# A change to a kernel

A Trainium2 kernel in raw Bass. Each change is traced through the code before it is run; then its result is given, and at the end why.

## The inputs

From the reference program:

~~~python
kernel_name = 'mk_conv_seq_d2_conv_nhwc512_r4_3c9ce2'
~~~

The reference program's inputs, by name, type and shape:

~~~text
x: float32 [4, 32, 32, 128]
L0_conv_attn_mask: float32 [16, 64, 64]
L0_conv_norm1_g: float32 [128]
L0_conv_norm1_b: float32 [128]
L0_conv_qkv_w: float32 [384, 128]
L0_conv_qkv_b: float32 [384]
L0_conv_proj_w: float32 [128, 128]
L0_conv_proj_b: float32 [128]
L0_conv_norm2_g: float32 [128]
L0_conv_norm2_b: float32 [128]
L0_conv_fc1_w: float32 [1024, 128]
L0_conv_fc1_b: float32 [1024]
L0_conv_fc2_w: float32 [128, 512]
L0_conv_fc2_b: float32 [128]
L1_conv_Wq: float32 [128, 16]
L1_conv_bq: float32 [16]
L1_conv_Wk: float32 [128, 16]
L1_conv_bk: float32 [16]
L1_conv_Wv: float32 [128, 128]
L1_conv_bv: float32 [128]
L1_conv_gamma: float32 [1]
~~~

## The kernel

This version passes the check below. Parts that the changes do not touch are left out, as marked.

~~~python
from contextlib import ExitStack
import concourse.bass as bass
import numpy as np
from concourse import mybir
F32 = mybir.dt.float32
F16 = mybir.dt.float16
BF16 = mybir.dt.bfloat16
ALU = mybir.AluOpType
ACT = mybir.ActivationFunctionType
AX = mybir.AxisListType
B, H, W, DIM = 4, 32, 32, 128
WIN, SHIFT = 8, 4
HEADS, HD = 16, 8
NWIN = (H // WIN) * (W // WIN)
WTOK = WIN * WIN
WPAIRS = NWIN // 2
PAIRS = WPAIRS * B
TOK = B * H * W
CHUNK = 512
CHUNKS = TOK // CHUNK
TPC = CHUNK // 128
HIDDEN = 4 * DIM
HBLK = HIDDEN // 128
SPLIT = HBLK - 1
CQK = DIM // 8
NB = H * W
BT = NB // 128
EPS = 1e-5
WSCALE = 64.0
MSCALE = 256.0
VSCALE = 16.0
ROWS = 32
HP = HEADS // 2
MAXROW = 3 * HD
BUFS = 4
def at(start, size):
    return bass.ds(start, size)
def build(nc, t):
    ctx = ExitStack()
    with ctx:
        def sb(name, shape, dt=F32):
            return ctx.enter_context(nc.sbuf_tensor(name, shape, dt))
        def sem(name):
            return ctx.enter_context(nc.semaphore(name))
# ... lines 45 to 54 left out
        ident = sb("ident", [128, 128])
# ... lines 56 to 62 left out
        fc1_w16 = sb("fc1_w16", [128, 2, 2 * HIDDEN], F16)
        fc1_b = sb("fc1_b", [128, 2 * HBLK])
        fc1_bias = sb("fc1_bias", [128, 2 * HBLK])
# ... lines 66 to 77 stand in the diff
        x_all = sb("x_all", [128, PAIRS, DIM])
        a_all = sb("a_all", [128, PAIRS, 2, HP, HD])
        ah = sb("ah", [128, 2, TPC, 128], F16)
# ... lines 81 to 83 left out
        x1 = sb("x1", [128, 2, TPC, DIM])
# ... lines 85 to 94 left out
        until_mlp = ExitStack()
# ... lines 96 to 103 stand in the diff
        ps = ctx.enter_context(nc.psum_tensor("ps", [128, 8, 512], F32))
# ... lines 105 to 112 left out
        x_loaded = [sem(f"x_loaded{c}") for c in range(CHUNKS)]
# ... lines 114 to 135 left out
        fc1_w_lo = sem("fc1_w_lo")
# ... lines 137 to 143 stand in the diff
        ln_norm = sem("ln_norm")
        ln_hi = sem("ln_hi")
# ... lines 146 to 152 stand in the diff
        r_done = sem("r_done")
# ... lines 154 to 163 left out
        q2_ready = sem("q2_ready")
        st_done = sem("st_done")
        exp_done = sem("exp_done")
        phi_done = sem("phi_done")
        plo_done = sem("plo_done")
        pv_done = sem("pv_done")
        rec_done = sem("rec_done")
        norm_done = sem("norm_done")
        def wait(eng, s, value):
            if not isinstance(value, int) or value > 0:
                eng.wait_ge(s, value)
# ... lines 175 to 195 left out
        h_done = sem("h_done")
# ... lines 197 to 203 stand in the diff
        GATE_BANK, UP_BANK = (1, 2), (3, 6)
        FIRST_BANK, FIRST_CHUNK = 4, 3
# ... lines 206 to 211 left out
        def in_range(c, lag):
            return not isinstance(c, int) or 0 <= c - lag < CHUNKS
        def mlp_pool(pool):
# ... lines 215 to 223 left out
            def low_of_a(c, u):
                pool.wait_ge(a_hi, c + 1)
                wait(pool, a_turned, c - 1)
                pool.tensor_tensor(al[:, u].rearrange("p t d -> p (t d)"),
                                   a_all[:, at(c * TPC, TPC)].rearrange("p t e h d -> p (t e h d)"),
                                   ah[:, u].rearrange("p t d -> p (t d)"), ALU.subtract).then_inc(a_lo, 1)
            def residual(c, u):
                pool.wait_ge(rest_loaded, REST_LOADS)
                wait(pool, x1_ready, c - 1)
                pool.tensor_tensor(xb[:, u], x_all[:, at(c * TPC, TPC)],
                                   proj_b[:].unsqueeze(1).broadcast_to([128, TPC, DIM]), ALU.add).then_inc(xb_ready, 1)
            def low_of_h(b, k):
# ... lines 236 to 241 stand in the diff
                if isinstance(c, int) and c == 1:
                    low_of_a(2, 0)
                if in_range(c, 1):
# ... lines 245 to 250 left out
                if in_range(c, -1):
                    residual(c + 1, 1 - u)
                if in_range(c, -2):
# ... lines 254 to 259 stand in the diff
                if left == 5:
                    residual(0, 0)
                if left == 4:
                    pool.wait_ge(fc1_w_hi, 1)
                    pool.tensor_tensor(fc1_w16[:, 1, :], w_scaled[:], fc1_w16[:, 0, :], ALU.subtract).then_inc(fc1_w_lo, 1)
# ... lines 265 to 268 left out
                if left == 0:
                    pool.wait_ge(fc2_w_hi, 1)
                    pool.tensor_tensor(fc2_w16[:, 1], fc2_ws[:, 0:SPLIT], fc2_w16[:, 0], ALU.subtract).then_inc(fc2_w_lo, 1)
# ... lines 272 to 280 left out
        def mlp_pe(pe):
            def fc1(b, v, k):
                if k == 0:
                    pe.wait_ge(l2_ready, b + 1)
                for block_, bank, done, used in ((HBLK + k, GATE_BANK[k % 2], gate_done, silu_done),
                                                 (k, UP_BANK[k % 2], up_done, h_done)):
                    wait(pe, used, b * HBLK + k - 1)
# ... lines 288 to 291 left out
            def fc2(b, k):
                if k == 0:
# ... lines 294 to 307 stand in the diff
                for k in range(TPC):
                    for n, (xs, ws) in enumerate(((0, 0), (0, 1), (1, 0))):
                        last = pe.matmul(ps[:, PRJ_BANK, 128 * k:128 * k + 128], a_t[:, u, k, xs, :],
                                         proj_w16[:, ws, :], start=(k == 0 and n == 0), stop=(n == 2),
                                         skip_group_check=True)
                last.then_inc(prj_done, 1)
# ... lines 314 to 318 left out
            def turn_a(c, u):
                out = ps[:, at_bank(c), :].bitcast(F16).rearrange("p (t s q) -> p t s q", t=TPC, s=2)
                for s, src in enumerate((ah, al)):
                    for k in range(TPC):
                        for e in range(2):
                            for r in range(2):
                                rows = slice(64 * r, 64 * r + 64)
# ... lines 326 to 331 stand in the diff
                for k in range(TPC):
                    last = pe.transpose(ps[:, YT_BANK, 128 * k:128 * k + 128], yn[:, u, 128 * k:128 * k + 128], ident[:])
                last.then_inc(l2_turned, 1)
            def first_batch(c, slot):
                if c == FIRST_CHUNK and slot in (0, 2):
                    h = slot // 2
                    pe.wait_ge(x2_done, h + 1)
# ... lines 339 to 341 left out
                if tile is not None:
# ... lines 343 to 346 left out
                    cols = slice(128 * n, 128 * n + 128)
                    left, right = ((xr[0:64, 0, cols], yr[0:64, 0, 0:512]),
                                   (yr[64:128, 0, cols], xr[64:128, 0, 512:1024]))[half]
                    pe.matmul(ps[:, FIRST_BANK, :], left, right, start=True, stop=True).then_inc(half_done, 1)
                if c == CHUNKS:
# ... lines 352 to 354 left out
                    if slot == 1:
                        pe.wait_ge(l2_ready, CHUNKS)
# ... lines 357 to 362 left out
            def body(c, u):
                v = 1 - u
                if in_range(c, 0):
                    project(c, u)
                if in_range(c, 1):
# ... lines 368 to 373 stand in the diff
                if in_range(c, 1):
                    fc1(c - 1, v, HBLK - 1)
                if in_range(c, -1):
                    turn_a(c + 1, v)
                first_batch(c, 3)
                if in_range(c, 1):
                    fc2(c - 1, 0)
                    first_batch(c, 4)
                    fc2(c - 1, SPLIT)
                    fc2(c - 1, 1)
                if in_range(c, 0):
# ... lines 385 to 397 stand in the diff
                    pe.wait_ge(qt_ready, PAIRS)
                    pe.wait_ge(proj_w_lo, 1)
                    project(0, 0)
                if left == 3:
                    bias()
                if left == 2:
# ... lines 404 to 406 left out
                    pe.wait_ge(mlo_done, PAIRS)
                    turn_y(0, 0)
                if left == 1:
                    pe.wait_ge(exp_done, PAIRS)
                    pe.wait_ge(fc1_w_lo, 1)
                    fc1(0, 0, 0)
            def bias():
                pe.wait_ge(rest_loaded, REST_LOADS)
                pe.wait_ge(at_ready, 1)
                for k in range(2 * HBLK):
# ... lines 417 to 423 stand in the diff
                dve.wait_ge(silu_done, b * HBLK + k + 1)
                wait(dve, h_used, b * HBLK)
                dve.scalar_tensor_tensor(out=hid[:, k, :], in0=ps[:, UP_BANK[k % 2], :],
                                         scalar=fc1_bias[:, k:k + 1], in1=sg[:, k % 2, :], op0=ALU.add,
                                         op1=ALU.mult).then_inc(h_done, 1)
# ... lines 429 to 435 stand in the diff
                dve.wait_ge(x1_ready, c + 1)
                wait(dve, l2_rstd, c - 1)
# ... lines 438 to 443 stand in the diff
                for k in range(TPC):
# ... lines 445 to 475 left out
            def first_batch(c, slot):
# ... lines 477 to 486 left out
                if c == CHUNKS:
# ... lines 488 to 490 left out
                        maxima_turned(dve, 0, FIRST_BANK)
# ... lines 492 to 497 stand in the diff
                    hidden(c - 1, 0)
                if in_range(c, 0):
# ... lines 500 to 521 left out
            def early(left):
# ... lines 523 to 534 left out
            def bias():
# ... lines 536 to 543 left out
        def mlp_act(act):
            def gate(b, k):
                act.wait_ge(gate_done, b * HBLK + k + 1)
                wait(act, h_done, b * HBLK + k - 1)
                act.activation(sg[:, k % 2, :], ps[:, GATE_BANK[k % 2], :], ACT.Silu,
                               bias=fc1_bias[:, HBLK + k:HBLK + k + 1], scale=1.0 / WSCALE).then_inc(silu_done, 1)
            def high_of_h(b, k):
                act.wait_ge(h_done, b * HBLK + k + 1)
                wait(act, h_used, b * HBLK)
                act.activation(hh[:, k, :], hid[:, k, :], ACT.Copy).then_inc(hh_done, 1)
            def high_of_a(c, u):
                act.wait_ge(norm_done, min(c * TPC + TPC, PAIRS) if isinstance(c, int) else PAIRS)
                wait(act, a_turned, c - 1)
                wait(act, a_lo, c - 1)
                act.activation(ah[:, u].rearrange("p t d -> p (t d)"),
                               a_all[:, at(c * TPC, TPC)].rearrange("p t e h d -> p (t e h d)"), ACT.Copy)\
                    .then_inc(a_hi, 1)
# ... lines 561 to 566 stand in the diff
                        act.wait_ge(pads_set, PADS + 2)
                    high_rows(act, 0, slot // 2)
                if c == CHUNKS:
                    if slot < 2:
                        high_rows(act, 1, slot)
                    if slot == 3:
                        act.activation(warm4[:], gbv[:, 0:1], ACT.Exp)
# ... lines 574 to 585 stand in the diff
                    gate(c - 1, 1)
# ... lines 587 to 599 left out
            def early(left):
                if left == 5:
                    act.wait_ge(fc1_w_scaled, 1)
                    act.activation(fc1_w16[:, 0, :], w_scaled[:], ACT.Copy).then_inc(fc1_w_hi, 1)
                if left == 2:
                    high_of_y(0, 0)
                if left == 1:
                    act.wait_ge(fc1_b_ready, 2)
                    act.activation(warm2[:], fc1_bias[:, 0:1], ACT.Silu)
                    act.activation(fc2_ws[:].rearrange("p k d -> p (k d)"), fc2_w[:].rearrange("p k d -> p (k d)"),
                                   ACT.Copy, scale=WSCALE).then_inc(fc2_w_scaled, 1)
# ... lines 611 to 618 stand in the diff
                if left == 4:
                    high_of_a(1, 1)
            def weights():
                act.wait_ge(rest_loaded, REST_LOADS)
# ... lines 623 to 629 stand in the diff
            stats = tmp("stats", [128, CHUNKS, TPC, 6])
            mv = tmp("mv", [128, CHUNKS, TPC, 2])
            veps = tmp("veps", [128, CHUNKS, TPC])
# ... lines 633 to 644 left out
            p_hi = tmp("p_hi", [128, 2, HEADS, WTOK], F16)
            p_lo = tmp("p_lo", [128, 2, HEADS, WTOK], F16)
            rec = tmp("rec", [128, 2, HP, 2])
# ... lines 648 to 654 stand in the diff
            FIRST, LAST = -2, PAIRS + 2
            LOOP_FROM, LOOP_TO = 12, PAIRS - 4
            LN_BANK = (PV_BANK, ST_BANK) + (T1_BANK,) * (CHUNKS - 2)
# ... lines 658 to 679 left out
            def valid(n, lag):
                return not isinstance(n, int) or 0 <= n - lag < PAIRS
# ... lines 682 to 704 left out
            def pe_pairs(pe):
# ... lines 706 to 723 left out
                def project(out, i, cols):
                    for n, (xs, ws) in enumerate(((0, 0), (0, 1), (1, 0))):
                        pe.matmul(out, xn_all[:, at(i, 1), xs, :].rearrange("p a q -> p (a q)"),
                                  qkv_w16[:, ws, cols], start=(n == 0), stop=False, skip_group_check=True)
                    return pe.matmul(out, sel33[:], qkv_b16[:, cols], start=False, stop=True,
                                     skip_group_check=True)
# ... lines 730 to 735 left out
                def scores(queries, keys, w, parts):
                    masked(S_BANK, w, 0, parts)
                    for c in range(4):
                        for e in range(2):
                            rows = slice(64 * e, 64 * e + 64)
# ... lines 741 to 745 left out
                def scores_turned(keys, queries, w, parts):
                    masked(ST_BANK, w, 1, parts)
                    for h in range(HEADS):
                        for e in range(2):
                            rows = slice(64 * e, 64 * e + 64)
# ... lines 751 to 759 left out
                def body(n, it, w, parts):
                    r = w % BUFS
                    u = r % 2
                    v = 1 - u
# ... lines 764 to 770 stand in the diff
                                  stop=True).then_inc(mask_summed, 1)
# ... lines 772 to 788 left out
                    if valid(n, 1):
                        wait(pe, q2_ready, n)
# ... lines 791 to 793 left out
                        scores_turned(k_t[:, (r - 1) % BUFS], q_t2[:, v], (w - 1) % WPAIRS, parts).then_inc(st_done, 1)
                    if valid(n, 3):
                        wait(pe, plo_done, n - 2)
                        wait(pe, norm_done, n - 3)
                        for hp in range(HP):
# ... lines 799 to 811 stand in the diff
                        turn(t2_ps, q_rows[:, r]).then_inc(t2_done, 1)
# ... lines 813 to 821 left out
            def _(dve):
# ... lines 823 to 866 left out
                def body(n, it, w):
# ... lines 868 to 870 left out
                    if valid(n, -2):
# ... lines 872 to 877 left out
                        last.then_inc(rope_done, 1)
# ... lines 879 to 884 left out
                    if valid(n, -1):
                        dve.wait_ge(t1_done, n + 2)
# ... lines 887 to 899 stand in the diff
                        dve.tensor_reduce(mx_ps, ps[:, S_BANK:S_BANK + 2, :].rearrange("p b (h k) -> p (b h) k", h=8),
# ... lines 901 to 904 left out
                        dve.tensor_scalar(hi, mx_ps, -1.0 / MSCALE, None, ALU.mult).then_inc(mhi_done, 1)
                        dve.wait_ge(mhi_done, n + 1)
                        dve.scalar_tensor_tensor(out=lo, in0=mx_ps, scalar=-1.0 / MSCALE, in1=hi,
                                                 op0=ALU.mult, op1=ALU.subtract).then_inc(mlo_done, 1)
# ... lines 909 to 913 left out
                    if valid(n, 3):
# ... lines 915 to 918 left out
                        for r in range(2):
                            rows = slice(64 * r, 64 * r + 64)
# ... lines 921 to 927 left out
            def _(act):
# ... lines 929 to 936 left out
                def copy(out, in_):
                    return act.activation(out, in_, ACT.Copy)
# ... lines 939 to 958 left out
                copy(qkv_w16[:, 0, :], w_scaled[:, 0:3 * DIM]).then_inc(qkv_w_hi, 1)
                ln_hi_of(0)
                ln_norm_of(1)
                def body(n, it, w):
# ... lines 963 to 965 left out
# ... lines 966 to 971 stand in the diff
                        wait(act, t1_done, n + 1)
                        copy(k_rows[:, u].rearrange("p h (r d) -> p h r d", d=HD)[:, :, 0:3:2, :],
                             rot[:, u, 1].unsqueeze(2).broadcast_to([128, HEADS, 2, HD])).then_inc(hi_done, 1)
                    if at_step(n, -2):
                        ln_hi_of(1)
                    if at_step(n, -1):
                        act.wait_ge(qt_ready, 1)
                        act.wait_ge(keys_set, 1)
                        for j in (2, 3):
                            rows = slice(ROWS * j, ROWS * j + ROWS)
                            act.dma_start(k_t[rows, 0, j], qk_t[rows, 0, 1]).then_inc(kz_ready[0], 16)
# ... lines 983 to 985 left out
                    if at_step(n, 0):
                        ln_norm_of(3)
                        act.wait_ge(attn_loaded, 16 * len(ATTN))
                        act.activation(proj_ws[:], proj_w[:], ACT.Copy, scale=WSCALE).then_inc(proj_w_scaled, 1)
                        act.wait_ge(proj_w_scaled, 1)
                        copy(proj_w16[:, 0, :], proj_ws[:]).then_inc(proj_w_hi, 1)
# ... lines 992 to 998 left out
                    if valid(n, 0):
# ... lines 1000 to 1012 stand in the diff
                        mlp_act(act)[3]()
# ... lines 1014 to 1017 left out
# ... lines 1018 to 1024 stand in the diff
                        pool.wait_ge(v_set, k)
                    pool.memset(part, value).then_inc(v_set, 1)
# ... lines 1027 to 1029 left out
                def ln_rstd_of(c):
                    pool.wait_ge(ln_stats, 2 * c + 2)
                    pool.tensor_tensor(veps[:, c, :], mv[:, c, :, 1], ln_const[:, 1, :], ALU.add).then_inc(ln_pool, 1)
                    pool.tensor_tensor(nmean[:, c, :], mv[:, c, :, 0], ln_const[:, 2, :], ALU.mult).then_inc(ln_pool, 1)
# ... lines 1034 to 1043 left out
                def body(n, it, w):
# ... lines 1045 to 1091 left out
        x2_all = sb("x2_all", [128, TOK])
        sg = sb("sg", [128, 2, CHUNK])
        hid = sb("hid", [128, HBLK, CHUNK])
        hh = sb("hh", [128, SPLIT, CHUNK], F16)
        hl = sb("hl", [128, SPLIT, CHUNK], F16)
# ... lines 1097 to 1102 left out
        y_ready = [sem(f"y_ready{k}") for k in range(3)]
# ... lines 1104 to 1111 stand in the diff
        mh_ready = sem("mh_ready")
        mt_done = sem("mt_done")
        mrow_ready = sem("mrow_ready")
# ... lines 1115 to 1129 left out
        PADS = 8
        gbv = sb("gbv", [128, DIM])
# ... lines 1132 to 1136 left out
        mrows = sb("mrows", [128, 2, NB], F16)
        mx = sb("mx4", [128, TILES])
        mxh = sb("mxh", [128, BT, 2])
# ... lines 1140 to 1146 stand in the diff
        pv4 = ps[:, PV4:PV4 + 3, 0:3 * (DIM + 4)].rearrange("p k (n d) -> p k n d", n=3)
# ... lines 1148 to 1157 left out
        def tokens(b, first, count):
            return x2_all[:, b * NB + first:b * NB + first + count]
# ... lines 1160 to 1169 left out
        def turn_maxima(pe, b, bank):
            pe.wait_ge(mh_ready, b * BT + BT)
            out = ps[:, bank, :].bitcast(F16)
            for n in range(BT):
                last = pe.transpose(out[:, 128 * n:128 * n + 128], mh[:, b % 2, n, :], ident16[:])
# ... lines 1175 to 1181 stand in the diff
            dve.wait_ge(fg_hi, count)
            if b == 3:
                dve.wait_ge(st4_done, BT)
            dve.scalar_tensor_tensor(out=xr[:, b % 3, 512 * h:512 * h + 512], in0=ps[:, fg_bank(b, h), :],
                                     scalar=fg_b[:, 0:1], in1=fgh[:, count % 2, :], op0=ALU.add,
                                     op1=ALU.subtract).then_inc(fg_ready, 1)
        def low_values(dve, b, h):
            dve.wait_ge(v4_hi, 2 * b + h + 1)
            dve.scalar_tensor_tensor(out=val[:, b % 2, 1, 4 * h:4 * h + 4, 0:DIM],
                                     in0=ps[:, v_bank(b, h), :].rearrange("p (n d) -> p n d", n=4),
                                     scalar=VSCALE, in1=val[:, b % 2, 0, 4 * h:4 * h + 4, 0:DIM],
                                     op0=ALU.mult, op1=ALU.subtract).then_inc(v4_ready, 1)
# ... lines 1194 to 1198 left out
        def high_rows(act, b, h):
# ... lines 1200 to 1202 left out
            act.activation(fgh[:, count % 2, :], ps[:, fg_bank(b, h), :], ACT.Identity, bias=fg_bm[:],
                           scale=fg_b[:, 1:2]).then_inc(fg_hi, 1)
        def high_values(act, b, h):
            act.wait_ge(v4_done, 2 * b + h + 1)
            wait(act, pv4_done, (b - 1) * BT)
            act.activation(val[:, b % 2, 0, 4 * h:4 * h + 4, 0:DIM],
                           ps[:, v_bank(b, h), :].rearrange("p (n d) -> p n d", n=4), ACT.Copy,
                           scale=VSCALE).then_inc(v4_hi, 1)
        def mlp_steps(eng, body):
            for c in range(1, CHUNKS + 2):
                body(c, c % 2)
        @block.gpsimd
        def _(pool):
# ... lines 1216 to 1224 stand in the diff
        def _(dve):
            body, early, bias = mlp_dve(dve)
# ... lines 1227 to 1233 stand in the diff
            return key >= TILES - BT and key % 2 == 1
# ... lines 1235 to 1239 left out
        def other_half(eng, b, h, side):
            eng.wait_ge(fg_ready, fg_count(b, h))
            part = slice(512 * h, 512 * h + 512)
            rows, other = slice(64 * side, 64 * side + 64), slice(64 - 64 * side, 128 - 64 * side)
            eng.dma_start(yr[rows, b % 3, part], xr[other, b % 3, part]).then_inc(y_ready[b % 3], 16)
        def maxima_of_step(T):
# ... lines 1246 to 1251 left out
            else:
# ... lines 1253 to 1262 stand in the diff
                    pe.wait_ge(y_ready[b % 3], 64 * (b // 3 + 1))
# ... lines 1264 to 1266 left out
                cols = slice(128 * n, 128 * n + 128)
# ... lines 1268 to 1270 left out
            def scores_turned(T):
                b, n = T // BT, T % BT
                if n == 0:
                    pe.wait_ge(mrow_ready, b + 1)
                wait(pe, exp4_done, T)
                cols = slice(128 * n, 128 * n + 128)
                pe.matmul(ps[:, ST4, :], yr[0:64, b % 3, cols], xr[0:64, b % 3, 0:512], start=True, stop=False,
                          skip_group_check=True)
                pe.matmul(ps[:, ST4 + 1, :], xr[64:128, b % 3, cols], yr[64:128, b % 3, 512:1024], start=True,
                          stop=False, skip_group_check=True)
                pe.matmul(ps[:, ST4, :], mconst[0:64, :], mrows[0:64, b % 2, 0:512], start=False, stop=True,
                          skip_group_check=True)
                pe.matmul(ps[:, ST4 + 1, :], mconst[64:128, :], mrows[64:128, b % 2, 512:1024], start=False,
                          stop=True, skip_group_check=True).then_inc(st4_done, 1)
            def values(T):
# ... lines 1286 to 1289 left out
                def term(j, i, n, weights, part, first, last):
                    return pe.matmul(pv4[:, j, i, 0:DIM + 1], weights[:, T % H_BUFS, 128 * n:128 * n + 128],
                                     val[:, b % 2, part, m, 0:DIM + 1], start=first, stop=last,
                                     skip_group_check=True)
# ... lines 1294 to 1305 left out
                else:
                    wait_low(pe, T)
                    for j in range(3):
                        for i, n in enumerate(blocks(j)):
                            term(j, i, n, eh, 0, False, False)
                            term(j, i, n, eh, 1, False, False)
# ... lines 1312 to 1327 stand in the diff
                    project_fg(pe, b + 2, 1)
                if n == 4 and b + 1 < B:
# ... lines 1330 to 1336 stand in the diff
                    project_v(pe, b + 1, 1)
                if n == 7 and b + 1 < B:
# ... lines 1339 to 1362 left out
                pe_last(pe)
# ... lines 1364 to 1374 stand in the diff
                for half in range(0, 128, 64):
                    last = dve.tensor_scalar(mh[:, b % 2, n, half + 1:half + 2], mh[:, b % 2, n, half:half + 1],
                                             -MSCALE, mx[:, k:k + 1], ALU.mult, ALU.add)
# ... lines 1378 to 1393 left out
            def finish(b, j):
# ... lines 1395 to 1401 left out
                dve.wait_ge(den_done, 3 * b + j + 1)
# ... lines 1403 to 1415 stand in the diff
                b, n = T // BT, T % BT
                if n == 7 and b + 1 < B:
                    maxima_turned(dve, b + 1, AUX)
# ... lines 1419 to 1426 stand in the diff
                        low_values(dve, b + 1, n - 4)
                for k in maxima_of_step(T)[1:]:
                    maximum(k)
                if b < B:
                    if by_vector(T):
                        dve.wait_ge(eh_done, T + 1)
                        wait(dve, pv4_done, T - H_BUFS + 1)
                        dve.tensor_tensor(el[:, T % H_BUFS, :], e4[:, T % E_BUFS, :], eh[:, T % H_BUFS, :],
                                          ALU.subtract).then_inc(el_last, 1)
# ... lines 1436 to 1439 left out
        def _(act):
            for T in range(TILES):
                b, n = T // BT, T % BT
# ... lines 1443 to 1448 stand in the diff
                    high_values(act, b + 1, n - 4)
                act.wait_ge(exp4_done, T + 1)
                wait(act, pv4_done, T - H_BUFS + 1)
                act.activation(eh[:, T % H_BUFS, :], e4[:, T % E_BUFS, :], ACT.Copy).then_inc(eh_done, 1)
        @block.gpsimd
        def _(pool):
            for T in range(TILES):
                if not by_vector(T):
                    pool.wait_ge(eh_done, T + 1)
                    wait(pool, pv4_done, T - H_BUFS + 1)
                    pool.tensor_tensor(el[:, T % H_BUFS, :], e4[:, T % E_BUFS, :], eh[:, T % H_BUFS, :],
                                       ALU.subtract).then_inc(el_done, 1)
# ... lines 1461 to 1487 left out
    rows = np.broadcast_to(ang[:, None, :], (WIN, WIN, d1)).reshape(WTOK, d1)
    cols = np.broadcast_to(ang[None, :, :], (WIN, WIN, d1)).reshape(WTOK, d1)
# ... lines 1490 to 1497 left out
def kernel(**inputs):
# ... lines 1499 to 1502 left out
    def L0(name):
        return a("L0_conv_" + name)
    def L1(name):
        return a("L1_conv_" + name)
# ... lines 1507 to 1518 left out
    data = {
# ... lines 1520 to 1533 left out
        "fc2_w": L0("fc2_w").T.reshape(HBLK, 128, DIM).transpose(1, 0, 2),
        "cols": np.stack([L0("fc2_b"), np.broadcast_to(L1("gamma"), (DIM,))], 1),
# ... lines 1536 to 1542 stand in the diff
    arrays, t = {}, {}
    for name, v in data.items():
        v = np.ascontiguousarray(v)
# ... lines 1546 to 1552 left out
~~~

## The check

Each version is built for the chip and then run in the instruction-level simulator with its race detector on. The run must end, and the outputs must be finite and agree with the reference within bounds. A version can fail by a data race, a semaphore race, a deadlock, NaN or inf, wrong values, a read of memory that it has not written, or a refusal by the build. The simulator fills memory that was never written with NaN and refuses most reads of bytes that still belong to an earlier tile. The race detector takes semaphore waits and drains, with what follows from them, as order. Queue order serves between TensorE's matmuls and transposes, except in the row-tile case below; on another engine it does not order a compute instruction's write after an earlier compute instruction's read, whatever the distance. It also counts as data races, when nothing orders them, two engines on one PSUM bank and 32-partition quadrant, reads included; two matmuls from different row tiles of one tiling mode into one bank and quadrant; and two Pool instructions in which different Q7 cores both read or both write the same 16 partitions, the cores being counted from each operand's start partition. A wait on an engine's compute instruction covers its earlier compute instructions. Most reads of SBUF or PSUM bytes last written under another tensor's name are refused, padding included.

## Change 1, to the kernel above

~~~diff
--- before.py
+++ after.py
@@ -66,12 +66,11 @@
         fc2_w = sb("fc2_w", [128, HBLK, DIM])
         fc2_ws = sb("fc2_ws", [128, HBLK, DIM])
         fc2_w16 = sb("fc2_w16", [128, 2, SPLIT, DIM], F16)
-        ident_s = sb("ident_s", [128, 128])
         cols = sb("cols", [128, 2])
         fg_w = sb("fg_w", [128, 128])
         fg_b = sb("fg_b", [128, 2])
         wv = sb("wv", [128, DIM])
-        bv = sb("bv", [128, DIM])
+        bv = sb("bv", [128, 2, DIM])
         ln_const = sb("ln_const", [128, 3, TPC])
         mask_max = sb("mask_max", [128, 1])
         mask_any = sb("mask_any", [128, 1])
@@ -96,8 +95,10 @@
         mask_f = until_mlp.enter_context(nc.sbuf_tensor("mask_f", [128, 2, WPAIRS, WTOK], F32))
         mask16 = until_mlp.enter_context(nc.sbuf_tensor("mask16", [128, 3, 2, WPAIRS, WTOK], BF16))
         xn_all = until_mlp.enter_context(nc.sbuf_tensor("xn_all", [128, PAIRS, 2, 128], F16))
-        v_hi = until_mlp.enter_context(nc.sbuf_tensor("v_hi", [128, 2, HP, 2, 2, HD + 1], F16))
-        v_lo = until_mlp.enter_context(nc.sbuf_tensor("v_lo", [128, 2, HP, 2, 2, HD + 1], F16))
+        v_hi_flat = until_mlp.enter_context(nc.sbuf_tensor("v_hi", [128, WPAIRS * HP * 4 * (HD + 1)], F16))
+        v_hi = v_hi_flat[:].rearrange("p (n h e r d) -> p n h e r d", n=WPAIRS, h=HP, e=2, r=2)
+        v_lo_flat = until_mlp.enter_context(nc.sbuf_tensor("v_lo", [128, WPAIRS * HP * 4 * (HD + 1)], F16))
+        v_lo = v_lo_flat[:].rearrange("p (n h e r d) -> p n h e r d", n=WPAIRS, h=HP, e=2, r=2)
         q_rows = until_mlp.enter_context(nc.sbuf_tensor("q_rows", [128, BUFS, HEADS, ROWS], F16))
         k_rows = until_mlp.enter_context(nc.sbuf_tensor("k_rows", [128, 2, HEADS, ROWS], F16))
         k_t = until_mlp.enter_context(nc.sbuf_tensor("k_t", [128, BUFS, 4, 4, 128], F16))
@@ -137,7 +138,9 @@
         fc2_w_scaled = sem("fc2_w_scaled")
         fc2_w_hi = sem("fc2_w_hi")
         fc2_w_lo = sem("fc2_w_lo")
-        ident_scaled = sem("ident_scaled")
+        x2_ready = sem("x2_ready")
+        x2_turned = sem("x2_turned")
+        x2_shifted = sem("x2_shifted")
         ln_stats = sem("ln_stats")
         ln_pool = sem("ln_pool")
         ln_rstd = sem("ln_rstd")
@@ -146,7 +149,6 @@
         ln_turned = sem("ln_turned")
         ln_ready = sem("ln_ready")
         qk_done = sem("qk_done")
-        v_done = sem("v_done")
         rope_done = sem("rope_done")
         vhi_done = sem("vhi_done")
         vlo_done = sem("vlo_done")
@@ -197,7 +199,6 @@
         hh_done = sem("hh_done")
         hl_done = sem("hl_done")
         h_used = sem("h_used")
-        mlp_done = sem("mlp_done")
         x2_done = sem("x2_done")
         pads_set = sem("pads_set")
         PRJ_BANK, YT_BANK, OUT_BANK = 5, 0, 7
@@ -236,6 +237,12 @@
                 pool.wait_ge(hh_done, b * SPLIT + k + 1)
                 wait(pool, h_used, b * HBLK)
                 pool.tensor_tensor(hl[:, k, :], hid[:, k, :], hh[:, k, :], ALU.subtract).then_inc(hl_done, 1)
+            def shift(c):
+                pool.wait_ge(x2_turned, c + 1)
+                pool.wait_ge(pads_set, PADS + 2)
+                rows = x_all[:, c * TPC:c * TPC + TPC]
+                pool.tensor_tensor(rows, rows, gbv[:].unsqueeze(1).broadcast_to([128, TPC, DIM]), ALU.add)\
+                    .then_inc(x2_shifted, 1)
             def body(c, u):
                 if in_range(c, 0):
                     rstd_of(c, u)
@@ -254,6 +261,10 @@
                     low_of_a(c + 2, u)
                 if c == FIRST_CHUNK - 1:
                     pads()
+                if c >= FIRST_CHUNK:
+                    if c == FIRST_CHUNK:
+                        shift(0)
+                    shift(c - 2)
             def early(left):
                 if left == 6:
                     low_of_a(0, 0)
@@ -294,14 +305,19 @@
                     wait(pe, x2_done, b)
                 if k == SPLIT:
                     pe.wait_ge(h_done, b * HBLK + k + 1)
-                    pe.matmul(ps[:, OUT_BANK, :], fc2_ws[:, k, :], hid[:, k, :], start=False, stop=False,
-                              skip_group_check=True).then_inc(h_used, 1)
                 else:
                     pe.wait_ge(hl_done, b * SPLIT + k + 1)
-                    for n, (ws, h) in enumerate(((0, hh), (1, hh), (0, hl))):
-                        last = pe.matmul(ps[:, OUT_BANK, :], fc2_w16[:, ws, k, :], h[:, k, :],
-                                         start=(k == 0 and n == 0), stop=False, skip_group_check=True)
-                    last.then_inc(h_used, 1)
+                for tile in range(TPC):
+                    rows = slice(128 * tile, 128 * tile + 128)
+                    if k == SPLIT:
+                        last = pe.matmul(ps[:, OUT_BANK, rows], hid[:, k, rows], fc2_ws[:, k, :], start=False,
+                                         stop=False, skip_group_check=True)
+                    else:
+                        for n, (ws, h) in enumerate(((0, hh), (1, hh), (0, hl))):
+                            last = pe.matmul(ps[:, OUT_BANK, rows], h[:, k, rows], fc2_w16[:, ws, k, :],
+                                             start=(k == 0 and n == 0 and tile == 0),
+                                             stop=(k == SPLIT - 1 and n == 2), skip_group_check=True)
+                last.then_inc(h_used, 1)
             def project(c, u):
                 pe.wait_ge(at_ready, c + 1)
                 wait(pe, x1_ready, c)
@@ -326,6 +342,11 @@
                                 last = pe.transpose(out[rows, k, s, 64 * e:64 * e + 64],
                                                     src[rows, u, k, 64 * e:64 * e + 64], ident16[rows, rows])
                 last.then_inc(a_turned, 1)
+            def turn_x2(c):
+                pe.wait_ge(x2_ready, c + 1)
+                for k in range(TPC):
+                    last = pe.transpose(ps[:, OUT_BANK, 128 * k:128 * k + 128], x_all[:, c * TPC + k, :], ident[:])
+                last.then_inc(x2_turned, 1)
             def turn_y(c, u):
                 pe.wait_ge(l2_norm, c + 1)
                 wait(pe, l2_ready, c)
@@ -368,6 +389,8 @@
                     for k in range(HBLK - 1):
                         if not (c == 1 and k == 0):
                             fc1(c - 1, v, k)
+                        if k == 0 and in_range(c, 2):
+                            turn_x2(c - 2)
                         first_batch(c, k)
                 if in_range(c, -1):
                     turn_a_waits(c + 1)
@@ -385,13 +408,9 @@
                     turn_y(c, u)
                 if in_range(c, 1):
                     fc2(c - 1, 2)
-                    for k in range(TPC):
-                        last = pe.matmul(ps[:, OUT_BANK, 128 * k:128 * k + 128], x1[:, v, k, :], ident_s[:],
-                                         start=False, stop=True, skip_group_check=True)
-                    last.then_inc(mlp_done, 1)
             def early(left):
                 if left == 5:
-                    pe.wait_ge(rope_done, PAIRS)
+                    pe.wait_ge(vlo_done, PAIRS)
                     turn_a_waits(0)
                     turn_a(0, 0)
                 if left == 4:
@@ -417,7 +436,7 @@
                     last = pe.matmul(ps[:, at_bank(0), k:k + 1], fc1_w[:, 128 * k:128 * k + 128], g1b1[:, 3:4],
                                      start=True, stop=True)
                 last.then_inc(fc1_b_sum, 1)
-            return body, early, bias
+            return body, early, bias, turn_x2
         def mlp_dve(dve):
             def hidden(b, k):
                 dve.wait_ge(up_done, b * HBLK + k + 1)
@@ -429,7 +448,7 @@
             def residual_sum(c, u):
                 dve.wait_ge(prj_done, c + 1)
                 dve.wait_ge(xb_ready, c + 1)
-                wait(dve, mlp_done, c - 1)
+                wait(dve, x2_ready, c - 1)
                 dve.scalar_tensor_tensor(out=x1[:, u].rearrange("p t q -> p (t q)"), in0=ps[:, PRJ_BANK, :],
                                          scalar=1.0 / WSCALE, in1=xb[:, u].rearrange("p t q -> p (t q)"),
                                          op0=ALU.mult, op1=ALU.add).then_inc(x1_ready, 1)
@@ -438,6 +457,12 @@
                 for k in range(TPC):
                     last = dve.bn_stats(stats2[:, u, k, :], x1[:, u, k, :])
                 last.then_inc(l2_stats, 1)
+            def total(c, u):
+                dve.wait_ge(h_used, c * HBLK + HBLK)
+                dve.scalar_tensor_tensor(out=x_all[:, c * TPC:c * TPC + TPC].rearrange("p t q -> p (t q)"),
+                                         in0=ps[:, OUT_BANK, :], scalar=1.0 / (WSCALE * WSCALE),
+                                         in1=x1[:, u].rearrange("p t q -> p (t q)"), op0=ALU.mult,
+                                         op1=ALU.add).then_inc(x2_ready, 1)
             def statistics(c, u):
                 dve.wait_ge(l2_stats, c * 2 + 1)
                 dve.memset(wait_here[:], 0.0)
@@ -492,6 +517,8 @@
                     if slot in (3, 4):
                         low_values(dve, 0, slot - 3)
             def body(c, u):
+                if in_range(c, 2):
+                    total(c - 2, u)
                 if c == CHUNKS:
                     first_maxima()
                 if c == 1:
@@ -561,6 +588,10 @@
             def high_of_y(c, u):
                 act.wait_ge(l2_turned, c + 1)
                 act.activation(y_t[:, u, 0, :], ps[:, YT_BANK, :], ACT.Copy).then_inc(l2_hi, 1)
+            def turned_x2(c):
+                act.wait_ge(x2_turned, c + 1)
+                act.activation(x2_all[:, c * CHUNK:c * CHUNK + CHUNK], ps[:, OUT_BANK, :], ACT.Identity,
+                               bias=cols[:, 0:1]).then_inc(x2_done, 1)
             def first_batch(c, slot):
                 if c == FIRST_CHUNK and slot in (0, 2):
                     if slot == 0:
@@ -574,12 +605,11 @@
                     if slot in (3, 4):
                         high_values(act, 0, slot - 3)
             def body(c, u):
-                if in_range(c, 2):
-                    act.wait_ge(mlp_done, c - 1)
-                    act.activation(x2_all[:, at((c - 2) * CHUNK, CHUNK)], ps[:, OUT_BANK, :],
-                                   ACT.Identity, bias=cols[:, 0:1], scale=1.0 / (WSCALE * WSCALE)).then_inc(x2_done, 1)
                 if in_range(c, 1):
                     gate(c - 1, 0)
+                if in_range(c, 2) and c <= CHUNKS:
+                    turned_x2(c - 2)
+                if in_range(c, 1):
                     if c == 1:
                         high_of_a(2, 0)
                     first_batch(c, 0)
@@ -611,8 +641,6 @@
                     act.wait_ge(fc2_w_scaled, 1)
                     act.activation(fc2_w16[:, 0].rearrange("p k d -> p (k d)"),
                                    fc2_ws[:, 0:SPLIT].rearrange("p k d -> p (k d)"), ACT.Copy).then_inc(fc2_w_hi, 1)
-                if left == 0:
-                    act.activation(ident_s[:], ident[:], ACT.Copy, scale=WSCALE * WSCALE).then_inc(ident_scaled, 1)
             def at_first(left):
                 if left == 6:
                     high_of_a(0, 0)
@@ -623,7 +651,7 @@
                 act.wait_ge(qkv_w_lo, 1)
                 act.activation(w_scaled[:], fc1_w[:], ACT.Identity, bias=0.0, scale=gains[:, 2:3])\
                     .then_inc(fc1_w_scaled, 1)
-            return body, early, at_first, weights
+            return body, early, at_first, weights, turned_x2
         with ExitStack() as st:
             def tmp(name, shape, dt=F32):
                 return st.enter_context(nc.sbuf_tensor(name, shape, dt))
@@ -648,7 +676,7 @@
             S_BANK, ST_BANK, QKV_BANK, T1_BANK, T2_BANK, PV_BANK = 0, 2, 4, 5, 6, 7
             qkv_ps = ps[:, QKV_BANK, :]
             mx_ps = ps[:, S_BANK, 0:HEADS]
-            v_ps = ps[:, T2_BANK, 256:256 + DIM]
+            v_ps = ps[:, QKV_BANK, 2 * DIM:3 * DIM]
             t1_ps = ps[:, T1_BANK, :].bitcast(F16).rearrange("p (a c q) -> p a c q", a=2, c=4)
             t2_ps = ps[:, T2_BANK, 0:256].bitcast(F16).rearrange("p (c q) -> p c q", c=4)
             pv_ps = ps[:, PV_BANK, 0:HP * 4 * (HD + 1)].rearrange("p (h e r d) -> p h e r d", h=HP, e=2, r=2)
@@ -764,7 +792,8 @@
                     if valid(n, -2):
                         wait(pe, rope_done, n + 2)
                         pe.wait_ge(ln_ready, (n + 2) // TPC + 1 if isinstance(n, int) and n < LOOP_FROM else CHUNKS)
-                        project(qkv_ps[:, 0:2 * DIM], n + 2, slice(0, 2 * DIM)).then_inc(qk_done, 1)
+                        wait(pe, vlo_done, n + 2)
+                        project(qkv_ps[:, 0:3 * DIM], n + 2, slice(0, 3 * DIM)).then_inc(qk_done, 1)
                     if at_step(n, -2):
                         pe.wait_ge(mask_top, 1)
                         pe.matmul(ps[0:1, T1_BANK, 0:1], mask_max[:], ln_const[:, 2, 0:1], start=True,
@@ -799,13 +828,9 @@
                             out = pv_ps[:, hp].rearrange("p e r d -> p (e r d)")
                             for k, (p, vals) in enumerate(((p_hi, v_hi), (p_hi, v_lo), (p_lo, v_hi))):
                                 last = pe.matmul(out, p[:, v, 2 * hp:2 * hp + 2, :].rearrange("p h q -> p (h q)"),
-                                                 vals[:, v, hp].rearrange("p e r d -> p (e r d)"),
+                                                 vals[:, (w - 3) % WPAIRS, hp].rearrange("p e r d -> p (e r d)"),
                                                  start=(k == 0 and hp == 0), stop=(k == 2), skip_group_check=True)
                         last.then_inc(pv_done, 1)
-                    if valid(n, 1):
-                        wait(pe, vlo_done, n - 1)
-                        wait(pe, q2_ready, n)
-                        project(v_ps, n - 1, slice(2 * DIM, 3 * DIM)).then_inc(v_done, 1)
                     if valid(n, 0):
                         wait(pe, mlo_done, n + 1)
                         wait(pe, q2_ready, n)
@@ -887,13 +912,14 @@
                         dve.tensor_copy(qk_t[:, v], t1_ps).then_inc(qt_ready, 1)
                     if at_step(n, -1):
                         ln_stats_of(3)
-                    if valid(n, 2):
-                        dve.wait_ge(vhi_done, n - 1)
+                    if valid(n, -2):
+                        dve.wait_ge(vhi_done, n + 3)
                         for e in range(2):
                             rows = slice(64 * e, 64 * e + 64)
                             last = dve.tensor_tensor(
-                                v_lo[rows, u, :, e, :, 0:HD], v_ps[rows, :].rearrange("p (h r d) -> p h r d", r=2, d=HD),
-                                v_hi[rows, u, :, e, :, 0:HD], ALU.subtract)
+                                v_lo[rows, (w + 2) % WPAIRS, :, e, :, 0:HD],
+                                v_ps[rows, :].rearrange("p (h r d) -> p h r d", r=2, d=HD),
+                                v_hi[rows, (w + 2) % WPAIRS, :, e, :, 0:HD], ALU.subtract)
                         last.then_inc(vlo_done, 1)
                     if valid(n, 0):
                         dve.wait_ge(s_done, n + 1)
@@ -966,6 +992,13 @@
                     if isinstance(n, int):
                         mlp_act(act)[2](LAST - n)
                     if valid(n, -2):
+                        act.wait_ge(rope_done, n + 3)
+                        wait(act, pv_done, n - 5)
+                        for e in range(2):
+                            rows = slice(64 * e, 64 * e + 64)
+                            last = copy(v_hi[rows, (w + 2) % WPAIRS, :, e, :, 0:HD],
+                                        v_ps[rows, :].rearrange("p (h r d) -> p h r d", r=2, d=HD))
+                        last.then_inc(vhi_done, 1)
                         act.wait_ge(r_done, n + 3)
                         copy(q_rows[:, (r + 2) % BUFS, :, 0:16].rearrange("p h (r d) -> p h r d", r=2),
                              rot[:, u, 0].unsqueeze(2).broadcast_to([128, HEADS, 2, HD]))
@@ -1000,13 +1033,6 @@
                         act.wait_ge(t2_done, n + 1)
                         copy(q_t2[:, u], t2_ps).then_inc(q2_ready, 1)
                     if valid(n, 1):
-                        act.wait_ge(v_done, n)
-                        wait(act, pv_done, n - 2)
-                        for e in range(2):
-                            rows = slice(64 * e, 64 * e + 64)
-                            last = copy(v_hi[rows, v, :, e, :, 0:HD],
-                                        v_ps[rows, :].rearrange("p (h r d) -> p h r d", r=2, d=HD))
-                        last.then_inc(vhi_done, 1)
                         act.wait_ge(exp_done, n)
                         copy(p_hi[:, v], e_buf[:, v]).then_inc(phi_done, 1)
                     if at_step(n, 0):
@@ -1018,7 +1044,7 @@
                 steps(act, body, mlp_act(act)[1])
             @block.gpsimd
             def _(pool):
-                for k, (part, value) in enumerate(((v_hi[:], 0.0), (v_lo[:], 0.0),
+                for k, (part, value) in enumerate(((v_hi_flat[:].bitcast(F32), 0.0), (v_lo_flat[:].bitcast(F32), 0.0),
                                                    (v_hi[0:64, :, :, 0, :, HD:HD + 1], WSCALE),
                                                    (v_hi[64:128, :, :, 1, :, HD:HD + 1], WSCALE))):
                     if k >= 1:
@@ -1104,8 +1130,6 @@
         v4_done = sem("v4_done")
         v4_hi = sem("v4_hi")
         v4_ready = sem("v4_ready")
-        xt_done = sem("xt_done")
-        xg_ready = sem("xg_ready")
         s4_done = sem("s4_done")
         max4_done = sem("max4_done")
         mh_hi = sem("mh_hi")
@@ -1140,7 +1164,6 @@
         e4 = sb("e4", [128, E_BUFS, NB])
         eh = sb("eh", [128, H_BUFS, NB], F16)
         el = sb("el", [128, H_BUFS, NB], F16)
-        xg = sb("xg", [128, 2, BT, DIM])
         rg = sb("rg", [128, BT])
         ob = sb("ob", [128, 2, BT, DIM])
         S4, ST4, PV4, AUX = 0, 2, 4, 7
@@ -1175,7 +1198,8 @@
             last.then_inc(mt_done, 1)
         def factors(dve):
             dve.wait_ge(pads_set, PADS)
-            dve.tensor_scalar(gbv[:], bv[:], cols[:, 1:2], None, ALU.mult).then_inc(pads_set, 1)
+            dve.scalar_tensor_tensor(out=gbv[:], in0=bv[:, 0], scalar=cols[:, 1:2], in1=bv[:, 1], op0=ALU.mult,
+                                     op1=ALU.add).then_inc(pads_set, 1)
             dve.tensor_scalar(fg_bm[:], fg_b[:, 0:1], fg_b[:, 1:2], None, ALU.mult).then_inc(pads_set, 1)
         def rows_of(dve, b, h):
             count = fg_count(b, h)
@@ -1216,9 +1240,8 @@
             body, early = mlp_pool(pool)
             mlp_steps(pool, body)
         def pe_mlp(pe):
-            body, early, bias = mlp_pe(pe)
+            body, early, bias, turn_x2 = mlp_pe(pe)
             pe.wait_ge(fc2_w_lo, 1)
-            pe.wait_ge(ident_scaled, 1)
             pe.wait_ge(vlo_done, PAIRS)
             mlp_steps(pe, body)
         @block.vector
@@ -1227,7 +1250,7 @@
             mlp_steps(dve, body)
         @block.scalar
         def _(act):
-            body, early, at_first, weights = mlp_act(act)
+            body, early, at_first, weights, turned_x2 = mlp_act(act)
             act.wait_ge(fc1_b_ready, 2)
             mlp_steps(act, body)
         def by_vector(key):
@@ -1253,10 +1276,6 @@
                 tiles = (T + AHEAD,)
             return [k for k in tiles if k < TILES]
         def pe_last(pe):
-            def turn_x(b, h):
-                for k in range(4):
-                    last = pe.transpose(ps[:, AUX, 128 * k:128 * k + 128], tokens(b, 512 * h + 128 * k, 128), ident[:])
-                last.then_inc(xt_done, 1)
             def scores(k):
                 b, n, bank = k // BT, k % BT, S4
                 if n == 0:
@@ -1312,16 +1331,11 @@
                             last = term(j, i, n, el, 0, False, True)
                         last.then_inc(pvb_done if j < 2 else pv4_done, 1)
             def projections(b, n):
-                if n == 0:
+                if n == 0 and b == 0:
+                    mlp_pe(pe)[3](CHUNKS - 1)
+                if n == 2 and b + 2 < B:
                     pe.wait_ge(mrow_ready, b + 1)
-                    if b == 0:
-                        pe.wait_ge(x2_done, CHUNKS)
-                    turn_x(b, 0)
-                if n == 1:
-                    pe.wait_ge(xg_ready, 2 * b + 1)
-                    turn_x(b, 1)
-                if n == 2 and b + 2 < B:
-                    pe.wait_ge(xg_ready, 2 * b + 2)
+                    pe.wait_ge(x2_done, CHUNKS)
                     project_fg(pe, b + 2, 0)
                 if n == 3 and b + 2 < B:
                     pe.wait_ge(fg_ready, fg_count(b + 2, 0))
@@ -1330,7 +1344,7 @@
                     if b + 2 < B:
                         pe.wait_ge(fg_ready, fg_count(b + 2, 1))
                     else:
-                        pe.wait_ge(xg_ready, 2 * b + 2)
+                        pe.wait_ge(mrow_ready, b + 1)
                     project_v(pe, b + 1, 0)
                 if n == 5 and b + 1 < B:
                     pe.wait_ge(v4_ready, 2 * b + 3)
@@ -1364,11 +1378,6 @@
         @block.vector
         def _(dve):
             dve.wait_ge(pads_set, PADS + 2)
-            def residual(b, h):
-                dve.wait_ge(xt_done, 2 * b + h + 1)
-                dve.tensor_tensor(xg[:, b % 2, 4 * h:4 * h + 4, :],
-                                  ps[:, AUX, :].rearrange("p (n d) -> p n d", n=4),
-                                  gbv[:].unsqueeze(1).broadcast_to([128, 4, DIM]), ALU.add).then_inc(xg_ready, 1)
             def maximum_low(k):
                 b, n = k // BT, k % BT
                 dve.wait_ge(mh_hi, k + 1)
@@ -1403,13 +1412,13 @@
                 dve.tensor_scalar(rg[:, n[0]:n[-1] + 1], pv4[:, j, 0:len(n), DIM], cols[:, 1:2], None, ALU.mult)\
                     .then_inc(rec4_done, 1)
                 if j == 0:
-                    dve.wait_ge(xg_ready, 2 * b + 2)
+                    dve.wait_ge(x2_shifted, 2 * b + 2)
                     if b >= 2:
                         dve.wait_ge(stored[u], 48)
                 dve.wait_ge(rec4_done, 3 * b + j + 1)
                 for i, k in enumerate(n):
                     last = dve.scalar_tensor_tensor(out=ob[:, u, k, :], in0=pv4[:, j, i, 0:DIM],
-                                                    scalar=rg[:, k:k + 1], in1=xg[:, u, k, :], op0=ALU.mult,
+                                                    scalar=rg[:, k:k + 1], in1=x_all[:, b * BT + k, :], op0=ALU.mult,
                                                     op1=ALU.add)
                 last.then_inc(o_ready, 1)
             for T in range(TILES + LAG):
@@ -1419,8 +1428,6 @@
                 for k in maxima_of_step(T)[:1]:
                     maximum(k)
                 if b < B:
-                    if n < 2:
-                        residual(b, n)
                     if n in (2, 3) and b + 2 < B:
                         rows_of(dve, b + 2, n - 2)
                     if n in (4, 5) and b + 1 < B:
@@ -1443,6 +1450,8 @@
                 act.wait_ge(st4_done, T + 1)
                 wait_low(act, T - E_BUFS)
                 act.activation(e4[:, T % E_BUFS, :], two(ST4), ACT.Exp).then_inc(exp4_done, 1)
+                if T == 0:
+                    mlp_act(act)[4](CHUNKS - 1)
                 if n in (2, 3) and b + 2 < B:
                     high_rows(act, b + 2, n - 2)
                 if n in (4, 5) and b + 1 < B:
@@ -1536,7 +1545,7 @@
         "fg_w": np.concatenate([np.tile(L1("Wq"), (1, 4)), np.tile(L1("Wk"), (1, 4))], 1),
         "fg_b": np.stack([np.concatenate([np.tile(L1("bq"), 4), np.tile(L1("bk"), 4)]), low], 1),
         "wv": L1("Wv"),
-        "bv": np.broadcast_to(L1("bv"), (128, DIM)),
+        "bv": np.broadcast_to(np.stack([L1("bv"), L0("fc2_b")]), (128, 2, DIM)),
         "ln_const": np.broadcast_to(np.array([-0.5, EPS, -1], np.float32)[:, None], (128, 3, TPC)),
     }
     nc = bacc.Bacc("TRN2", target_bir_lowering=False, num_devices=1)
~~~

### Trace

1. Hunks in order.
- `ident_s` goes; `bv` becomes [128, 2, DIM].
- `v_hi`, `v_lo` grow from 2 slots to WPAIRS = 8, as flat tensors with views.
- `ident_scaled`, `v_done`, `mlp_done`, `xt_done`, `xg_ready` and `xg` go; `x2_ready`, `x2_turned`, `x2_shifted` come.
- Pool gains `shift`, in place on `x_all`.
- fc2 swaps operands, writing tokens by features in OUT_BANK (7) in four 128-column tiles.
- PE gains `turn_x2`; DVE gains `total` into `x_all`; ACT gains `turned_x2`.
- V is projected with Q and K into QKV_BANK (4), columns 256:384; `v_ps` moves there from bank 6.
- The ACT `v_hi` copy moves from the `valid(n, 1)` block to `valid(n, -2)`, and its `pv_done` wait changes from n - 2 to n - 5. The DVE `v_lo` step moves likewise.
- The zero memsets use an F32 bitcast.
- In the last stage `turn_x`, `residual` and `xg` go, and `finish` reads `x_all`.

2. fc2 accumulation. The start flag is set only for k = 0, n = 0, tile = 0. The PSUM page of the Trainium skill says that this clears the bits of the whole 2 KiB bank, so tiles 1 to 3 find clear bits and overwrite, then accumulate. The result is hid.T @ fc2_w, scaled by WSCALE twice through `hid` and `fc2_ws`; `total` multiplies by 1/(WSCALE*WSCALE). The values agree.

3. Bank 7 over the MLP steps. At c = 2, DVE `total(0, 0)` waits `h_used` 4, the end of the previous PE body's fc2. PE `turn_x2(0)` waits `x2_ready` 1. ACT `turned_x2(0)` waits `x2_turned` 1. PE fc2(1, 0) waits `x2_done` 1. At c = 9 only `total(7, 1)` runs, and chunk 7 is turned by `mlp_pe(pe)[3](CHUNKS - 1)` at T = 0. ACT reads it after its first exp, and PE waits `x2_done` 8 at n == 2 before reusing AUX. Every hand-over has a semaphore.

4. Are `x_all` writes ordered? `total` follows `x1_ready`, which followed `xb_ready`, Pool's read of the same rows. `shift(c)` waits `x2_turned`, so both DVE's write and PE's read are over. Pool c = 3 runs shifts 0 and 1, and c = 9 runs shift 7. `finish` waits `x2_shifted` 2b + 2. The residual includes fc2_b through `gbv = bv*gamma + fc2_b`, matching the bias in `turned_x2`. `residual_sum` waits `x2_ready` c - 1, so `x1` is free.

5. Bank 4 with V included. PE at step n waits `rope_done` n + 2 and `vlo_done` n + 2, covering pair n + 1. DVE ropes pair n + 2; ACT waits `rope_done` n + 3 before reading `v_ps`; DVE waits `vhi_done` n + 3 before its second read. Thus ACT and DVE never overlap there. 384 columns fit the bank. At the tail, `vlo_done` PAIRS at left 5 (n = 29) protects `turn_a(0, 0)`, and pair 31 is projected in that same step's body, so no cycle appears.

6. The `v_hi` slots. At step n slot (w + 2) % 8 last held pair n - 6, so `pv_done` n - 5 is the exact count. PV at step n reads slot (w - 3) % 8, and PE has seen `vlo_done` far enough; at the tail the early wait for 32 covers pair 31. The zero memsets stand first in Pool's block, and the layer norm's Pool results, on which the first projection depends, come later on Pool. A wait on an engine's compute instruction covers its earlier compute instructions, so the first copy at n = -2 follows them. The F32 bitcast is of 2304 halves, an even count.

7. The removed ACT block took `wait(act, pv_done, n - 2)` with it. It stood directly before `copy(p_hi[:, v], e_buf[:, v])`. Did that copy need it? `p_hi` has two slots. At step n the copy writes pair n - 1 in slot v; PV reads `p[:, v]` for pair n - 3 at the same step. So the copy must follow PV of pair n - 3, count n - 2. The new wait, n - 5, covers only pair n - 6.

8. Does another wait cover it? Middle trip n = 10: ACT waits `t2_done` 11 before copying `q_t2`, then reaches the `p_hi` copy. On PE in step 10 the order is scores_turned of pair 9, PV of pair 7, then the `valid(n, 0)` block ending in `turn(t2_ps, ...)` with `t2_done`. PV of pair 7 is earlier on PE than the turn, so `t2_done` 11 covers it. The middle trips are closed by that line, up to n = 31.

9. Last trip n = 32. `valid(32, 1)` holds for pair 31, so ACT copies into `p_hi[:, 1]`. `valid(32, 0)` is false (PAIRS = 32), so there is no `t2_done` wait. `valid(32, -2)` is false too, so there is no `pv_done` wait; the last was at n = 29 for 24. PE at step 32 first issues scores_turned of pair 31 with `st_done` 32, then PV of pair 29, which reads `p_hi[:, 1]`. ACT's remaining printed wait is `exp_done` 32, on its own exp. That exp needs the scores of pair 31, issued on PE before PV of pair 29, so it does not cover the PV.

10. Could something else order it? `t2_done` 32 from step 31 covers PV of pair 28 only. A wait on `plo_done` for `e_buf` reuse would concern an input of PV 29, not its end. `at_first` at left 2 does nothing, and `high_of_y(0, 0)` belongs to early, after the body. The exp's own waits are left out, but the exp touches `e_buf` and the ST bank, neither of which calls for `pv_done` of pair 29. Pool's p_lo waits are unseen as well. On the printed lines ACT's write of `p_hi[:, 1]` and PE's read for pair 29 have no order.

11. Space: `v_hi` and `v_lo` each grow from 1152 to 4608 bytes, while `ident_s` and `xg` free 512 and 8192 in other scopes; the total cannot be formed.

12. Forecast. The new MLP transposition and V placement hold together. The fault met first is the lost `pv_done` wait before the `p_hi` copy, exposed only at n = 32: a write after read between ACT and TensorE without order, expected as a data race. The doubt left is a `pv_done` wait among the unseen ACT lines.

Verdict before the run: it fails with a data race (chance of passing: 32 in 100).

### Result

The version failed with a data race.

~~~text
RaceCondition: Single-core race (core 0)
WRITE(p_hi) without proper synchronization with prior op READ(p_hi) which is PE instruction #2704, but this WRITE is only synchronized with PE instructions through #2702.
Prior Instruction I-5198 :  PE Matmult out=[dt.float32@ps_set+3584:[[4096, 128], [1, 36]]] in=[dt.float16@v_lo_set+1440:[[2304, 128], [1, 36]], dt.float16@p_hi_set+1024:[[2048, 128], [1, 128]]] start_tensor_calc=False stop_tensor_calc=False tile_size=(128, 128) tile_position=(0, 0) 
Current Instruction I-1470 : ACT Activation wait:S[exp_done]>=32 out=[dt.float16@p_hi_set+1024:[[2048, 128], [1, 1024]]] in=[dt.float32@e_buf_set+1024:[[2048, 128], [1, 1024]], 0, 1, 0] func=ActivationFunctionType.Copy  update:S[phi_done]++1
~~~

## Trying a fix

Step 9 found this fault: the `exp_done` 32 copy into `p_hi` at offset 1024 lacks order after PE #2704; its PE order reaches only #2702. Restoring `pv_done` n - 2 before that copy supplies count 30, also protecting Pool's later `p_lo` write through `phi_done`.

~~~diff
--- before.py
+++ after.py
@@ -1035,4 +1035,5 @@
                     if valid(n, 1):
                         act.wait_ge(exp_done, n)
+                        wait(act, pv_done, n - 2)
                         copy(p_hi[:, v], e_buf[:, v]).then_inc(phi_done, 1)
                     if at_step(n, 0):
~~~

At n = 32 the restored wait needs count 30, the end of PV for pair 29, the last reader of slot 1. That PV needs `plo_done` 30 and `norm_done` 29, from earlier pairs, so no cycle appears. No space or values change. The remaining risk is a second fault in the new MLP transposition or residual path, which the first race may have hidden; its printed hand-overs look complete. Chance of passing: 76 in 100.

The patched version passed the check.

The patched version passed; it was not run on a chip. The line cures the fault and gives up no part of the change; up to n = 31 `t2_done` already gave this order. "from earlier pairs" is false of `plo_done` 30, which reaches pair 29, that PV's own. The remark on Pool's `p_lo` write is a guess at left-out lines. The MLP and residual hunks were run only together with the rest of the change.

## Why change 1 failed

The deciding rule comes from the Trainium skill's architecture page: engines run in parallel, and only semaphores order them. Before the change two waits in the removed ACT block protected the copy: `pv_done` n - 2, and `v_done` n, whose projection stood after PV on PE. A chip is exposed too: a PV held back until after the copy, for instance by its `norm_done` wait, would read overwritten weights. That was not run.

The trace in hindsight. The forecast was right, and by the real cause. Steps 7 to 9 decided it and hold: the lost wait, the cover by `t2_done` in the middle trips, and n = 32, the last trip that runs the copy, where both `valid` blocks fall away. Step 7 left out that `v_done` n, removed with the block, had covered the same PV. Step 10 rested on left-out lines: the exp's own waits, Pool's `p_lo` waits, and the claim that early comes "after the body", since `steps` is not printed. The first run settles the doubt kept in step 12: no unseen ACT wait orders this PV before the copy. It also settles the space question of step 11, which left out the 512 bytes that `bv` gains. The trace named no second fault, and the pass of the patched version showed none.

To carry over. When a block with a semaphore wait is moved or removed, check which later accesses on that engine also leaned on the wait, and test the remaining cover in every trip, above all in the drain iterations, where the conditional blocks that carry the other waits no longer run.
